# A change to a kernel

A Trainium2 kernel in Tile for eight cores. Each change is traced through the code before it is run; then its result is given, and at the end why.

## The inputs

From the reference program:

~~~python
kernel_name = 'mk_seq_postln_d1_jaxref_r4_94e149'
~~~

The reference program's inputs, by name, type and shape, before any split over the cores:

~~~text
L0_attn_x: bfloat16 [16, 1024, 256]
L0_attn_qW: bfloat16 [4, 64, 64]
L0_attn_qb: bfloat16 [4, 64]
L0_attn_kW: bfloat16 [4, 64, 64]
L0_attn_kb: bfloat16 [4, 64]
L0_attn_vW: bfloat16 [4, 64, 64]
L0_attn_vb: bfloat16 [4, 64]
L0_attn_oW: bfloat16 [4, 64, 64]
L0_attn_ob: bfloat16 [4, 64]
L0_attn_J: bfloat16 [256]
L0_ffn_router_w: bfloat16 [16, 256]
L0_ffn_correction_bias: bfloat16 [16]
L0_ffn_gate_w: bfloat16 [16, 256, 64]
L0_ffn_up_w: bfloat16 [16, 256, 64]
L0_ffn_down_w: bfloat16 [16, 64, 256]
L0_ffn_shared_gate_w: bfloat16 [512, 256]
L0_ffn_shared_up_w: bfloat16 [512, 256]
L0_ffn_shared_down_w: bfloat16 [256, 512]
~~~

## The kernel

This version passes the check below.

~~~python
import math
import numpy as np
import ml_dtypes
import concourse.bass as bass
import concourse.tile as tile
from concourse import mybir
BF = mybir.dt.bfloat16
F32 = mybir.dt.float32
I32 = mybir.dt.int32
AF = mybir.ActivationFunctionType
OP = mybir.AluOpType
AX = mybir.AxisListType
T = 1024
NB = 2
D = 256
def input_shard_spec():
    return {"L0_attn_x": (("core_a", "core_b", "hbm"), None, None)}
def _constants():
    f = np.zeros((128, 128 * (1 + 8 + 8 + 16) + 128), np.float32)
    ident = np.eye(128, dtype=np.float32)
    ns = np.zeros((128, 8, 128), np.float32)
    rb = np.zeros((128, 8, 128), np.float32)
    for i in range(8):
        for c in range(4):
            for d in range(16):
                ns[32 * c + d, i, 16 * i + d] = 1
                rb[16 * i + d, i, 32 * c + d] = 1
    ss = np.zeros((128, 4, 32), np.float32)
    sb = np.zeros((128, 4, 4, 128), np.float32)
    for g in range(4):
        for j in range(4):
            ss[32 * j + 16, g, 4 * g + j] = 1
            ss[32 * j + 16, g, 16 + 4 * g + j] = 1
            for q in range(4):
                sb[32 * q + 4 * g + j, q, g, 32 * j : 32 * j + 32] = 1
    return (
        np.concatenate(
            [ident, ns.reshape(128, -1), rb.reshape(128, -1), ss.reshape(128, -1), sb.reshape(128, -1)],
            axis=1,
        ).astype(ml_dtypes.bfloat16),
        ident,
    )
MIX = [[0, 1, 2, 3], [5, 0, 3, 6], [6, 7, 0, 1], [7, 2, 5, 0]]
BSIGN = np.array([[1, 1, 1, 1], [-1, 1, -1, 1], [-1, 1, 1, -1], [-1, -1, 1, 1]], np.float32)
def kernel(tc: tile.TileContext, ins: dict, outs: list) -> None:
    nc = tc.nc
    I = {k.replace("L0_", ""): v for k, v in ins.items()}
    x_in = I["attn_x"]
    out = outs[0]
    cb_np, id_np = _constants()
    cb_dram = nc.inline_tensor(cb_np, name="const_bf")
    id_dram = nc.inline_tensor(id_np, name="const_id")
    sg_dram = nc.inline_tensor(BSIGN, name="const_sign")
    from contextlib import ExitStack
    with ExitStack() as es:
        P1 = es.enter_context(tc.sbuf_pool(name="p1", bufs=1))
        P2 = es.enter_context(tc.sbuf_pool(name="p2", bufs=2))
        PP = es.enter_context(tc.sbuf_pool(name="pp", bufs=18))
        PB = es.enter_context(tc.tile_pool(name="big", bufs=3, space=bass.MemoryType.PSUM))
        PM = es.enter_context(tc.tile_pool(name="misc", bufs=2, space=bass.MemoryType.PSUM))
        DR = es.enter_context(tc.tile_pool(name="dram", bufs=2, space=bass.MemoryType.DRAM))
        def big():
            return PB.tile([128, 2, 512], F32, name="big")
        def misc():
            return PM.tile([128, 512], F32, name="misc")
        xtok = P1.tile([128, NB, 8, D], BF, name="xtok")
        for b in range(NB):
            for hf in range(2):
                (nc.sync if hf == 0 else nc.scalar).dma_start(
                    out=xtok[:, b, 4 * hf : 4 * hf + 4, :],
                    in_=x_in[b, 512 * hf : 512 * hf + 512, :].rearrange("(n p) c -> p n c", p=128),
                )
            if b == 0:
                const = P1.tile([128, cb_np.shape[1]], BF, name="const")
                nc.sync.dma_start(out=const[:], in_=cb_dram[:, :])
                wst = {}
                for m in ("k", "q", "v"):
                    wst[m] = P1.tile([128, 8, 64], BF, name="wst_" + m)
                    for hf in range(2):
                        (nc.scalar if hf == 0 else nc.gpsimd).dma_start(
                            out=wst[m][64 * hf : 64 * hf + 64, 0:4, :],
                            in_=I["attn_%sW" % m][:, :, :].rearrange("w d o -> d w o"),
                        )
                bst = P1.tile([4, 4, 64], BF, name="bst")
                for n, m in enumerate("qkvo"):
                    nc.gpsimd.dma_start(out=bst[:, n, :], in_=I["attn_%sb" % m][:, :])
                sgn = P1.tile([4, 4], F32, name="sgn")
                nc.gpsimd.dma_start(out=sgn[:], in_=sg_dram[:, :])
        ident = const[:, 0:128]
        o_ = 128
        NSEL = const[:, o_ : o_ + 1024].rearrange("p (i m) -> p i m", i=8)
        o_ += 1024
        RBC = const[:, o_ : o_ + 1024].rearrange("p (i m) -> p i m", i=8)
        o_ += 1024
        SSEL = const[:, o_ : o_ + 128].rearrange("p (g m) -> p g m", g=4)
        o_ += 128
        SBC = const[:, o_ : o_ + 2048].rearrange("p (q g m) -> p q g m", q=4, g=4)
        identf = P1.tile([128, 128], F32, name="identf")
        nc.sync.dma_start(out=identf[:], in_=id_dram[:, :])
        wq = P1.tile([128, 2, 4, 4, 32], BF, name="wq")
        wk = P1.tile([128, 2, 4, 4, 32], BF, name="wk")
        wv = P1.tile([128, 2, 4, 64], BF, name="wv")
        nc.gpsimd.memset(wk[:], 0.0)
        nc.gpsimd.memset(wq[:], 0.0)
        bl = P1.tile([4, 2, 4, 4, 32], BF, name="bl")
        nc.vector.memset(bl[:], 0.0)
        ones4 = P1.tile([4, 128], BF, name="ones4")
        nc.vector.memset(ones4[:], 1.0)
        V = [P1.tile([128, 8, 288], BF, name="V%d" % b) for b in range(NB)]
        for b in range(NB):
            nc.gpsimd.memset(V[b][:], 1.0)
        def build(m, dst, engs):
            nc.vector.tensor_scalar_mul(wst[m][:, 4:8, :], wst[m][:, 0:4, :], -1.0)
            n = 0
            for ci in range(4):
                h0 = 64 * (ci % 2)
                kc = ci // 2
                for co in range(4):
                    src = wst[m][h0 : h0 + 64, MIX[ci][co], :]
                    if m != "v":
                        s = src.rearrange("p (g d) -> p g d", g=4)
                        d = dst[h0 : h0 + 64, kc, :, co, 0:16]
                    else:
                        s = src
                        d = dst[h0 : h0 + 64, kc, co, :]
                    e = engs[n % len(engs)]
                    n += 1
                    if e is nc.scalar:
                        e.copy(d, s)
                    else:
                        e.tensor_copy(d, s)
        build("k", wk, [nc.vector, nc.scalar, nc.gpsimd])
        build("q", wq, [nc.vector, nc.scalar, nc.gpsimd])
        for co in range(4):
            nc.vector.tensor_scalar_mul(
                bl[:, :, :, co, 0:16],
                bst[:, 0:2, :].rearrange("p m (g d) -> p m g d", g=4),
                sgn[:, co : co + 1],
            )
        pb_ = misc()
        for m in range(2):
            for g in range(4):
                nc.tensor.matmul(
                    pb_[:, 4 * m + g : 4 * m + g + 1],
                    lhsT=bl[:, m, g, :, :].rearrange("p c d -> p (c d)"),
                    rhs=ones4[:, 0:1],
                    start=True,
                    stop=True,
                )
        bcol = P1.tile([128, 8], F32, name="bcol")
        nc.vector.tensor_copy(bcol[:], pb_[:, 0:8])
        blr = P1.tile([4, 2, 4, 64], BF, name="blr")
        for co in range(4):
            nc.vector.tensor_scalar_mul(blr[:, :, co, :], bst[:, 2:4, :], sgn[:, co : co + 1])
        pr_ = misc()
        nc.tensor.matmul(
            pr_[:], lhsT=ones4[:], rhs=blr[:].rearrange("p m c o -> p (m c o)"), start=True, stop=True
        )
        brow = P1.tile([128, 2, 256], F32, name="brow")
        nc.vector.tensor_copy(brow[:], pr_[:].rearrange("p (m o) -> p m o", m=2))
        xT = [P1.tile([128, 2, T], BF, name="xT%d" % b) for b in range(NB)]
        KT = [P1.tile([128, 4, T], BF, name="KT%d" % b) for b in range(NB)]
        QT = [P1.tile([128, 4, T], BF, name="QT%d" % b) for b in range(NB)]
        def xpose(b, hf, head):
            t = misc()
            tb = t[:].bitcast(BF).rearrange("p (k n) -> p k n", k=2)
            for i in range(4):
                for kc in range(2):
                    nc.tensor.transpose(
                        tb[:, kc, 128 * i : 128 * i + 128],
                        xtok[:, b, 4 * hf + i, 128 * kc : 128 * kc + 128],
                        ident,
                    )
            nc.vector.tensor_copy(xT[b][:, :, 512 * hf : 512 * hf + 512], tb)
        class Norm:
            pass
        def norm_begin(b, m, head):
            st = Norm()
            st.b, st.m, st.head = b, m, head
            st.qb = P1.tile([128, 8, 512], BF, name="qb")
            st.sq = P1.tile([128, 8, 512], BF, name="sq")
            st.w = wq if m == "q" else wk
            st.mi = 0 if m == "q" else 1
            return st
        def norm_proj(st, pair):
            t = big()
            for h in range(2):
                i = 2 * pair + h
                blk, g = i // 4, i % 4
                for kc in range(2):
                    nc.tensor.matmul(
                        t[:, h, :],
                        lhsT=st.w[:, kc, g, :, :].rearrange("p c d -> p (c d)"),
                        rhs=xT[st.b][:, kc, 512 * blk : 512 * blk + 512],
                        start=(kc == 0),
                        stop=(kc == 1),
                    )
            for h in range(2):
                i = 2 * pair + h
                g = i % 4
                col = bcol[:, 4 * st.mi + g : 4 * st.mi + g + 1]
                nc.vector.tensor_scalar_add(st.qb[:, i, :], t[:, h, :], col)
                if st.head:
                    nc.scalar.activation(st.sq[:, i, :], t[:, h, :], AF.Square, bias=col)
                else:
                    nc.gpsimd.tensor_tensor(st.sq[:, i, :], st.qb[:, i, :], st.qb[:, i, :], op=OP.mult)
        def newton(y, v, iters, pool, tag, last=None):
            sh = list(v.shape)
            vh = pool.tile(sh, F32, name=tag + "_vh")
            t = pool.tile(sh, F32, name=tag + "_t")
            nc.vector.tensor_scalar(
                y.bitcast(I32), v.bitcast(I32), -0.5, 1597463007.0, op0=OP.mult, op1=OP.add
            )
            nc.vector.tensor_scalar_mul(vh[:], v, -0.5)
            for k in range(iters):
                nc.vector.tensor_tensor(t[:], y, y, op=OP.mult)
                nc.vector.tensor_tensor(t[:], t[:], vh[:], op=OP.mult)
                dst = last if (last is not None and k == iters - 1) else y
                nc.vector.scalar_tensor_tensor(dst, t[:], 1.5, y, op0=OP.add, op1=OP.mult)
        def norm_sum(st):
            n2 = misc()
            for i in range(8):
                nc.tensor.matmul(n2[:], lhsT=NSEL[:, i, :], rhs=st.sq[:, i, :], start=(i == 0), stop=(i == 7))
            v = P1.tile([128, 512], F32, name="nv")
            y = P1.tile([128, 512], F32, name="ny")
            st.r = P1.tile([128, 512], BF, name="nr")
            nc.vector.tensor_scalar_add(v[:], n2[:], 1e-6)
            newton(y[:], v[:], 2, P1, "nn", last=st.r[:])
        def norm_mul(st, pair):
            t = big()
            dst = QT[st.b] if st.m == "q" else KT[st.b]
            for h in range(2):
                i = 2 * pair + h
                nc.tensor.matmul(t[:, h, :], lhsT=RBC[:, i, :], rhs=st.r[:], start=True, stop=True)
            for h in range(2):
                i = 2 * pair + h
                blk, g = i // 4, i % 4
                nc.vector.tensor_tensor(
                    dst[:, g, 512 * blk : 512 * blk + 512], st.qb[:, i, :], t[:, h, :], op=OP.mult
                )
        def vproj(b, pr):
            t = misc()
            for h in range(2):
                st = 2 * pr + h
                for kc in range(2):
                    nc.tensor.matmul(
                        t[:, 256 * h : 256 * h + 256],
                        lhsT=xT[b][:, kc, 128 * st : 128 * st + 128],
                        rhs=wv[:, kc, :, :].rearrange("p c o -> p (c o)"),
                        start=(kc == 0),
                        stop=(kc == 1),
                    )
            for h in range(2):
                st = 2 * pr + h
                nc.vector.tensor_tensor(
                    V[b][:, st, 0:272].rearrange("p (h d) -> p h d", d=17)[:, :, 0:16],
                    t[:, 256 * h : 256 * h + 256].rearrange("p (h d) -> p h d", d=16),
                    brow[:, 0, :].rearrange("p (h d) -> p h d", d=16),
                    op=OP.add,
                )
        def proj_pieces(b, head):
            ps = []
            ps.append(lambda: xpose(b, 0, head))
            ps.append(lambda: xpose(b, 1, head))
            for m in ("k", "q"):
                box = {}
                def beg(m=m, box=box):
                    box["s"] = norm_begin(b, m, head)
                    norm_proj(box["s"], 0)
                ps.append(beg)
                for pr in range(1, 4):
                    ps.append(lambda pr=pr, box=box: norm_proj(box["s"], pr))
                ps.append(lambda box=box: norm_sum(box["s"]))
                for pr in range(4):
                    ps.append(lambda pr=pr, box=box: norm_mul(box["s"], pr))
            for pr in range(4):
                ps.append(lambda pr=pr: vproj(b, pr))
            return ps
        pro = proj_pieces(0, True)
        for p in pro[:-4]:
            p()
        build("v", wv, [nc.gpsimd, nc.vector])
        for p in pro[-4:]:
            p()
        wo = P1.tile([128, 4, 256], BF, name="wo")
        wg = P1.tile([128, 2, 1536], BF, name="wg")
        wu = P1.tile([128, 2, 1536], BF, name="wu")
        wd = P1.tile([128, 12, 256], BF, name="wd")
        rw = P1.tile([128, 2, 16], F32, name="rw")
        cbias = P1.tile([128, 16], F32, name="cbias")
        def late_weights():
            ps = []
            def loads():
                nc.gpsimd.memset(wo[:], 0.0)
                ost = P1.tile([16, 4, 8, 64], BF, name="ost", tag="qb")
                for g in range(4):
                    nc.sync.dma_start(
                        out=ost[:, g, 0:4, :],
                        in_=I["attn_oW"][:, 16 * g : 16 * g + 16, :].rearrange("w d o -> d w o"),
                    )
                for kc in range(2):
                    for w, nm in ((wg, "gate"), (wu, "up")):
                        nc.sync.dma_start(
                            out=w[:, kc, 0:1024].rearrange("p (e h) -> p e h", e=16),
                            in_=I["ffn_%s_w" % nm][:, 128 * kc : 128 * kc + 128, :].rearrange("e p h -> p e h"),
                        )
                nc.sync.dma_start(
                    out=wd[:, 0:8, :],
                    in_=I["ffn_down_w"][:, :, :].rearrange("(k e) h c -> (e h) k c", e=2),
                )
                return ost
            box = {}
            def p0():
                box["ost"] = loads()
                sst = P1.tile([128, 3, 4, 256], BF, name="sst", tag="sq")
                nc.sync.dma_start(
                    out=sst[:, 0], in_=I["ffn_shared_gate_w"][:, :].rearrange("(n p) c -> p n c", p=128)
                )
                nc.sync.dma_start(
                    out=sst[:, 1], in_=I["ffn_shared_up_w"][:, :].rearrange("(n p) c -> p n c", p=128)
                )
                nc.sync.dma_start(
                    out=sst[:, 2].rearrange("p a c -> p (a c)").rearrange("p (n s) -> p n s", n=2),
                    in_=I["ffn_shared_down_w"][:, :].rearrange("(n p) s -> p n s", p=128),
                )
                rst = P1.tile([16, 256], BF, name="rst")
                nc.sync.dma_start(out=rst[:], in_=I["ffn_router_w"][:, :])
                cst = P1.tile([128, 16], BF, name="cst")
                nc.sync.dma_start(
                    out=cst[:], in_=I["ffn_correction_bias"][:].unsqueeze(0).partition_broadcast(128)
                    if False
                    else bass_bcast(I["ffn_correction_bias"], 128, 16)
                )
                box.update(sst=sst, rst=rst, cst=cst)
            ps.append(p0)
            def p1():
                ost = box["ost"]
                nc.gpsimd.tensor_scalar(ost[:, :, 4:8, :], ost[:, :, 0:4, :], -1.0, 0.0, op0=OP.mult, op1=OP.add)
                for ci in range(4):
                    for co in range(4):
                        nc.gpsimd.tensor_copy(
                            wo[32 * ci : 32 * ci + 16, :, 64 * co : 64 * co + 64], ost[:, :, MIX[ci][co], :]
                        )
                nc.gpsimd.tensor_copy(cbias[:], box["cst"][:])
            ps.append(p1)
            def tr(which, half):
                sst = box["sst"]
                t = misc()
                tb = t[:].bitcast(BF)
                if which < 2:
                    dst = (wg, wu)[which]
                    for kc in range(2):
                        for i in range(2):
                            n = 2 * half + i
                            nc.tensor.transpose(
                                tb[:, 256 * kc + 128 * i : 256 * kc + 128 * i + 128],
                                sst[:, which, n, 128 * kc : 128 * kc + 128],
                                ident,
                            )
                    nc.vector.tensor_copy(
                        dst[:, :, 1024 + 256 * half : 1024 + 256 * half + 256],
                        tb[:, 0:512].rearrange("p (k n) -> p k n", k=2),
                    )
                else:
                    src = sst[:, 2].rearrange("p a c -> p (a c)").rearrange("p (n s) -> p n s", n=2)
                    for i in range(2):
                        ch = 2 * half + i
                        for n in range(2):
                            nc.tensor.transpose(
                                tb[:, 256 * i + 128 * n : 256 * i + 128 * n + 128],
                                src[:, n, 128 * ch : 128 * ch + 128],
                                ident,
                            )
                    nc.vector.tensor_scalar_mul(
                        wd[:, 8 + 2 * half : 10 + 2 * half, :],
                        tb[:, 0:512].rearrange("p (k n) -> p k n", k=2),
                        0.5,
                    )
            for which in range(3):
                for half in range(2):
                    ps.append(lambda which=which, half=half: tr(which, half))
            def rt():
                t = misc()
                tb = t[:].bitcast(BF)
                for kc in range(2):
                    nc.tensor.transpose(
                        tb[:, 16 * kc : 16 * kc + 16], box["rst"][:, 128 * kc : 128 * kc + 128], ident[0:16, 0:16]
                    )
                nc.vector.tensor_copy(rw[:], tb[:, 0:32].rearrange("p (k e) -> p k e", k=2))
            ps.append(rt)
            return ps
        def bass_bcast(h, p, n):
            a = h[:]
            return bass.AP(tensor=a.tensor, offset=a.offset, ap=[[0, p], [1, n]])
        class Blk:
            pass
        def attn_units(b, t0, TB):
            nsc = 512 // TB
            U = 8 // nsc
            B = Blk()
            B.b, B.t0, B.TB = b, t0, TB
            B.P = {}
            B.O = P2.tile([128, 4, TB], BF, name="O")
            def unit(g, u):
                tl = [big(), big()]
                for s in range(nsc):
                    sc = nsc * u + s
                    for j in range(4):
                        nc.tensor.matmul(
                            tl[j // 2][:, j % 2, s * TB : (s + 1) * TB],
                            lhsT=KT[b][32 * j : 32 * j + 32, g, 128 * sc : 128 * sc + 128],
                            rhs=QT[b][32 * j : 32 * j + 32, g, t0 : t0 + TB],
                            start=True,
                            stop=True,
                        )
                for k in range(2):
                    p = PP.tile([128, 2, 512], BF, name="P")
                    nc.scalar.activation(p[:], tl[k][:], AF.Exp, scale=0.25)
                    B.P[(g, u, k)] = p
            def burst(g):
                av = misc()
                for sc in range(8):
                    u, s = sc // nsc, sc % nsc
                    for j in range(4):
                        h = 4 * j + g
                        nc.tensor.matmul(
                            av[32 * j : 32 * j + 32, 0:TB],
                            lhsT=V[b][:, sc, 17 * h : 17 * h + 32],
                            rhs=B.P[(g, u, j // 2)][:, j % 2, s * TB : (s + 1) * TB],
                            start=(sc == 0),
                            stop=(sc == 7),
                        )
                nc.vector.tensor_copy(B.O[:, g, :], av[:, 0:TB])
            B.units = [(g, u) for g in range(4) for u in range(U)]
            B.U = U
            B.unit, B.burst = unit, burst
            return B
        def post_pieces(B):
            b, t0, TB = B.b, B.t0, B.TB
            nq = TB // 128
            ps = []
            S = Blk()
            def sums():
                cs = misc()
                for q in range(nq):
                    for g in range(4):
                        nc.tensor.matmul(
                            cs[32 * q : 32 * q + 32, 0:128],
                            lhsT=SSEL[:, g, :],
                            rhs=B.O[:, g, 128 * q : 128 * q + 128],
                            start=(g == 0),
                            stop=(g == 3),
                        )
                S.rc = P2.tile([128, 128], BF, name="rc")
                with nc.allow_low_precision(reason="softmax denominators, used in bf16"):
                    nc.vector.reciprocal(S.rc[0 : 32 * nq, :], cs[0 : 32 * nq, 0:128])
                S.On = P1.tile([128, 4, TB], BF, name="On")
            ps.append(sums)
            def bc(g):
                t = misc()
                for q in range(nq):
                    nc.tensor.matmul(
                        t[:, 128 * q : 128 * q + 128],
                        lhsT=SBC[0 : 32 * nq, q, g, :],
                        rhs=S.rc[0 : 32 * nq, :],
                        start=True,
                        stop=True,
                    )
                nc.vector.tensor_tensor(S.On[:, g, :], B.O[:, g, :], t[:, 0:TB], op=OP.mult)
            for g in range(4):
                ps.append(lambda g=g: bc(g))
            def ln_stats(y, mv, i):
                st = P2.tile([128, 6], F32, name="bst6")
                nc.vector.bn_stats(st[:], y)
                nc.vector.bn_aggr(mv[:, i, :], st[:])
            def ln_rstd(mv, n, tag):
                v = P2.tile([128, n], F32, name=tag + "v")
                y = P2.tile([128, n], F32, name=tag + "y")
                nc.vector.tensor_scalar_add(v[:], mv[:, 0:n, 1], 1e-5)
                newton(y[:], v[:], 3, P2, tag)
                return y
            def oproj(pr):
                if pr == 0:
                    S.y = P1.tile([128, 4, 256], F32, name="y1", tag="qb")
                    S.mv = P2.tile([128, 4, 2], F32, name="mv1")
                n = min(2, nq)
                t = misc()
                for i in range(n):
                    tt = 2 * pr + i
                    xt = (t0 // 128) + tt
                    xb = P2.tile([128, 256], F32, name="xb")
                    nc.gpsimd.tensor_tensor(xb[:], xtok[:, b, xt, :], brow[:, 1, :], op=OP.add)
                    for g in range(4):
                        nc.tensor.matmul(
                            t[:, 256 * i : 256 * i + 256],
                            lhsT=S.On[:, g, 128 * tt : 128 * tt + 128],
                            rhs=wo[:, g, :],
                            start=(g == 0),
                            stop=(g == 3),
                        )
                    nc.vector.tensor_tensor(S.y[:, tt, :], t[:, 256 * i : 256 * i + 256], xb[:], op=OP.add)
                    ln_stats(S.y[:, tt, :], S.mv, tt)
            for pr in range(max(1, nq // 2)):
                ps.append(lambda pr=pr: oproj(pr))
            def ln1():
                S.x1 = P1.tile([128, 4, 256], F32, name="x1")
                r = ln_rstd(S.mv, nq, "l1")
                for tt in range(nq):
                    nc.vector.tensor_scalar(
                        S.x1[:, tt, :], S.y[:, tt, :], S.mv[:, tt, 0:1], r[:, tt : tt + 1],
                        op0=OP.subtract, op1=OP.mult,
                    )
            ps.append(ln1)
            FB = min(256, TB)
            for f in range(TB // FB):
                ps += ffn_pieces(S, b, t0 + f * FB, f * FB // 128, FB, ln_stats, ln_rstd)
            return ps
        blk_no = [0]
        def ffn_pieces(S, b, t0, tt0, FB, ln_stats, ln_rstd):
            nt = FB // 128
            nch = 512 // FB
            F = Blk()
            ps = []
            def xt():
                t = misc()
                for kc in range(2):
                    for i in range(nt):
                        nc.tensor.transpose(
                            t[:, FB * kc + 128 * i : FB * kc + 128 * i + 128],
                            S.x1[:, tt0 + i, 128 * kc : 128 * kc + 128],
                            identf[:],
                        )
                F.xb = P2.tile([128, 2, FB], BF, name="x1Tb")
                F.xf = P1.tile([128, 2, FB], F32, name="x1Tf", tag="ny")
                tv = t[:, 0 : 2 * FB].rearrange("p (k n) -> p k n", k=2)
                nc.vector.tensor_copy(F.xb[:], tv)
                nc.vector.tensor_copy(F.xf[:], tv)
                F.h = P2.tile([128, 12, FB], BF, name="h")
            ps.append(xt)
            def router():
                n = nt
                t = misc()
                for i in range(n):
                    for kc in range(2):
                        nc.tensor.matmul(
                            t[:, 16 * i : 16 * i + 16],
                            lhsT=F.xf[:, kc, 128 * i : 128 * i + 128],
                            rhs=rw[:, kc, :],
                            start=(kc == 0),
                            stop=(kc == 1),
                        )
                R = lambda nm, sh: P1.tile([128] + sh, F32, name="r_" + nm)
                G = nc.vector
                s = R("s", [n, 16])
                sb = R("sb", [n, 16])
                nc.scalar.activation(s[:].rearrange("p n e -> p (n e)"), t[:, 0 : 16 * n], AF.Exp, scale=-1.0)
                G.tensor_scalar_add(s[:], s[:], 1.0)
                G.reciprocal(s[:], s[:])
                G.tensor_tensor(sb[:], s[:], cbias[:].unsqueeze(1).to_broadcast([128, n, 16]), op=OP.add)
                q = sb[:].rearrange("p n (g e) -> p (n g) e", g=4)
                mx = R("mx", [4 * n, 2])
                sm = R("sm", [4 * n, 2])
                gs = R("gs", [4 * n])
                g2 = R("g2", [4 * n])
                G.tensor_tensor(mx[:], q[:, :, 0:2], q[:, :, 2:4], op=OP.max)
                G.tensor_tensor(sm[:], q[:, :, 0:2], q[:, :, 2:4], op=OP.add)
                G.tensor_tensor(gs[:], mx[:, :, 0], mx[:, :, 1], op=OP.add)
                G.tensor_tensor(g2[:], sm[:, :, 0], sm[:, :, 1], op=OP.max)
                G.tensor_tensor(gs[:], gs[:], g2[:], op=OP.max)
                gt = R("gt", [n, 4, 4])
                eq = R("eq", [n, 4, 4])
                gv = gs[:].rearrange("p (n g) -> p n g", g=4)
                other = gv.unsqueeze(2).to_broadcast([128, n, 4, 4])
                mine = gv.unsqueeze(3).to_broadcast([128, n, 4, 4])
                G.tensor_tensor(gt[:], other, mine, op=OP.is_gt)
                G.tensor_tensor(eq[:], other, mine, op=OP.is_equal)
                G.tensor_tensor(eq[:], eq[:], tri[:].unsqueeze(1).to_broadcast([128, n, 4, 4]), op=OP.mult)
                G.tensor_tensor(gt[:], gt[:], eq[:], op=OP.add)
                rk = R("rk", [n, 4])
                G.reduce_sum(rk[:], gt[:], axis=AX.X)
                G.tensor_scalar(rk[:], rk[:], 1.5, -1e30, op0=OP.is_gt, op1=OP.mult)
                mk = R("mk", [n, 16])
                G.tensor_tensor(
                    mk[:].rearrange("p n (g e) -> p n g e", g=4),
                    sb[:].rearrange("p n (g e) -> p n g e", g=4),
                    rk[:].unsqueeze(3).to_broadcast([128, n, 4, 4]),
                    op=OP.add,
                )
                t8 = R("t8", [n, 8])
                rep = R("rep", [n, 16])
                for i in range(n):
                    G.max(t8[:, i, :], mk[:, i, :])
                G.tensor_copy(t8[:, :, 4:8], t8[:, :, 0:4])
                for i in range(n):
                    G.match_replace(rep[:, i, :], t8[:, i, :], mk[:, i, :], 1e30)
                G.tensor_tensor(rep[:], rep[:], mk[:], op=OP.not_equal)
                G.tensor_tensor(s[:], s[:], rep[:], op=OP.mult)
                ws = R("ws", [n])
                G.reduce_sum(ws[:], s[:], axis=AX.X)
                G.tensor_scalar_add(ws[:], ws[:], 1e-20)
                G.reciprocal(ws[:], ws[:])
                G.tensor_scalar_mul(ws[:], ws[:], 0.5)
                G.tensor_tensor(s[:], s[:], ws[:].unsqueeze(2).to_broadcast([128, n, 16]), op=OP.mult)
                t2 = misc()
                for i in range(n):
                    nc.tensor.transpose(t2[0:16, 128 * i : 128 * i + 128], s[:, i, :], identf[:])
                ct = P2.tile([16, FB], BF, name="ct")
                G.tensor_copy(ct[:], t2[0:16, 0:FB])
                cd = DR.tile([16, 256], BF, name="cd")
                nc.sync.dma_start(out=cd[:, 0:FB], in_=ct[:])
                F.cb = P1.tile([128, 8, FB], BF, name="cb", tag="sq")
                a = cd[:, 0:FB]
                for e1 in range(2):
                    nc.sync.dma_start(
                        out=F.cb[64 * e1 : 64 * e1 + 64, :, :],
                        in_=bass.AP(
                            tensor=a.tensor, offset=a.offset + 256 * e1, ap=[[0, 64], [512, 8], [1, FB]]
                        ),
                    )
            ps.append(router)
            def chunk(c0):
                t = big()
                for half, w in ((0, wg), (1, wu)):
                    for i in range(nch):
                        c = c0 + i
                        for kc in range(2):
                            nc.tensor.matmul(
                                t[:, half, FB * i : FB * i + FB],
                                lhsT=w[:, kc, 128 * c : 128 * c + 128],
                                rhs=F.xb[:, kc, :],
                                start=(kc == 0),
                                stop=(kc == 1),
                            )
                th = P2.tile([128, 512], F32, name="th")
                a = P2.tile([128, 512], F32, name="a")
                nc.scalar.activation(th[:], t[:, 0, :], AF.Tanh, scale=0.5)
                nc.vector.scalar_tensor_tensor(a[:], th[:], 1.0, t[:, 0, :], op0=OP.add, op1=OP.mult)
                hv = F.h[:, c0 : c0 + nch, :].rearrange("p c n -> p (c n)")
                nc.vector.tensor_tensor(hv, a[:], t[:, 1, :], op=OP.mult)
                if c0 < 8:
                    nc.gpsimd.tensor_tensor(
                        hv, hv, F.cb[:, c0 : c0 + nch, :].rearrange("p c n -> p (c n)"), op=OP.mult
                    )
            for c0 in list(range(8, 12, nch)) + list(range(0, 8, nch)):
                ps.append(lambda c0=c0: chunk(c0))
            def down():
                t = misc()
                F.y = P1.tile([128, 2, 256], F32, name="y2", tag="nv")
                F.mv = P2.tile([128, 2, 2], F32, name="mv2")
                order = list(range(8, 12)) + list(range(8))
                for i in range(nt):
                    for n, c in enumerate(order):
                        nc.tensor.matmul(
                            t[:, 256 * i : 256 * i + 256],
                            lhsT=F.h[:, c, 128 * i : 128 * i + 128],
                            rhs=wd[:, c, :],
                            start=(n == 0),
                            stop=(n == 11),
                        )
                    nc.vector.tensor_tensor(
                        F.y[:, i, :], t[:, 256 * i : 256 * i + 256], S.x1[:, tt0 + i, :], op=OP.add
                    )
                    ln_stats(F.y[:, i, :], F.mv, i)
            ps.append(down)
            def fin():
                r = ln_rstd(F.mv, nt, "l2")
                o = P2.tile([128, nt, 256], BF, name="o")
                for i in range(nt):
                    nc.vector.tensor_scalar(
                        o[:, i, :], F.y[:, i, :], F.mv[:, i, 0:1], r[:, i : i + 1],
                        op0=OP.subtract, op1=OP.mult,
                    )
                every = DR.tile([128, 8, nt * 256], BF, name="every")
                with tc.collective(replica_groups=[list(range(8))], shared_outs=[every[:]], sems=1) as cc:
                    (recv,) = cc.sems
                    inc = cc.remote_dma_broadcast_einops(
                        every[:], o[:].rearrange("p n c -> p (n c)"), remote_sem=recv, repeat="R p f -> S p R f"
                    )
                    cc.wait_inc(recv, 16, acquire=[every[:]])
                dst = out[:, :, :].rearrange("(r b) t c -> b r t c", b=2)[b]
                for i in range(nt):
                    nc.sync.dma_start(
                        out=dst[:, t0 + 128 * i : t0 + 128 * i + 128, :].rearrange("r p c -> p r c"),
                        in_=every[:].rearrange("p r (n c) -> p r n c", n=nt)[:, :, i, :],
                    )
            ps.append(fin)
            return ps
        tri = P1.tile([128, 4, 4], F32, name="tri")
        nc.gpsimd.memset(tri[:], 0.0)
        for i in range(1, 4):
            nc.gpsimd.memset(tri[:, i, 0:i], 1.0)
        blocks = [(0, 0, 512), (0, 512, 512), (1, 0, 512), (1, 512, 512)]
        pend = late_weights() + proj_pieces(1, False)
        i1 = len(pend)
        prevB = None
        carry = None
        for (b, t0, TB) in blocks:
            if b == 1 and not getattr(nc, "_x", None):
                pass
            B = attn_units(b, t0, TB)
            if b == 1 or True:
                pass
            n = len(B.units)
            done = 0
            for k, (g, u) in enumerate(B.units):
                B.unit(g, u)
                if u == min(1, B.U - 1):
                    if g > 0:
                        B.burst(g - 1)
                    elif carry is not None:
                        carry.burst(3)
                        pend = post_pieces(carry) + pend
                        carry = None
                want = math.ceil(len(pend) * 1.0 / max(1, n - k - 1)) if pend else 0
                if carry is None:
                    for _ in range(want):
                        if pend:
                            pend.pop(0)()
            while pend:
                pend.pop(0)()
            carry = B
        carry.burst(3)
        for p in post_pieces(carry):
            p()
~~~

## The check

Each version is built for the chip and then run in the instruction-level simulator with its race detector on. The run must end, and the outputs must be finite and agree with the reference within bounds. A version can fail by a data race, a semaphore race, a deadlock, NaN or inf, wrong values, a read of memory that it has not written, or a refusal by the build. The simulator fills memory that was never written with NaN and refuses most reads of bytes that still belong to an earlier tile. Tile gives a tile its slot at its first write; tiles of one tag take their slots in the order in which the code first writes them, while other ready work may be reordered; a deadlock over slots is found when the kernel is built.

## Change 1, to the kernel above

~~~diff
--- before.py
+++ after.py
@@ -55,7 +55,7 @@
     with ExitStack() as es:
         P1 = es.enter_context(tc.sbuf_pool(name="p1", bufs=1))
         P2 = es.enter_context(tc.sbuf_pool(name="p2", bufs=2))
-        PP = es.enter_context(tc.sbuf_pool(name="pp", bufs=18))
+        PP = es.enter_context(tc.sbuf_pool(name="pp", bufs=16))
         PB = es.enter_context(tc.tile_pool(name="big", bufs=3, space=bass.MemoryType.PSUM))
         PM = es.enter_context(tc.tile_pool(name="misc", bufs=2, space=bass.MemoryType.PSUM))
         DR = es.enter_context(tc.tile_pool(name="dram", bufs=2, space=bass.MemoryType.DRAM))
@@ -64,28 +64,42 @@
         def misc():
             return PM.tile([128, 512], F32, name="misc")
         xtok = P1.tile([128, NB, 8, D], BF, name="xtok")
-        for b in range(NB):
-            for hf in range(2):
-                (nc.sync if hf == 0 else nc.scalar).dma_start(
-                    out=xtok[:, b, 4 * hf : 4 * hf + 4, :],
-                    in_=x_in[b, 512 * hf : 512 * hf + 512, :].rearrange("(n p) c -> p n c", p=128),
-                )
-            if b == 0:
-                const = P1.tile([128, cb_np.shape[1]], BF, name="const")
-                nc.sync.dma_start(out=const[:], in_=cb_dram[:, :])
-                wst = {}
-                for m in ("k", "q", "v"):
-                    wst[m] = P1.tile([128, 8, 64], BF, name="wst_" + m)
-                    for hf in range(2):
-                        (nc.scalar if hf == 0 else nc.gpsimd).dma_start(
-                            out=wst[m][64 * hf : 64 * hf + 64, 0:4, :],
-                            in_=I["attn_%sW" % m][:, :, :].rearrange("w d o -> d w o"),
-                        )
-                bst = P1.tile([4, 4, 64], BF, name="bst")
-                for n, m in enumerate("qkvo"):
-                    nc.gpsimd.dma_start(out=bst[:, n, :], in_=I["attn_%sb" % m][:, :])
-                sgn = P1.tile([4, 4], F32, name="sgn")
-                nc.gpsimd.dma_start(out=sgn[:], in_=sg_dram[:, :])
+        def load_x(b, hf, eng):
+            eng.dma_start(
+                out=xtok[:, b, 4 * hf : 4 * hf + 4, :],
+                in_=x_in[b, 512 * hf : 512 * hf + 512, :].rearrange("(n p) c -> p n c", p=128),
+            )
+        wst = {}
+        for m in ("k", "q", "v"):
+            wst[m] = P1.tile([128, 8, 64], BF, name="wst_" + m)
+        bst = P1.tile([4, 4, 64], BF, name="bst")
+        sgn = P1.tile([4, 4], F32, name="sgn")
+        const = P1.tile([128, cb_np.shape[1]], BF, name="const")
+        identf = P1.tile([128, 128], F32, name="identf")
+        def load_w(m, hf, eng):
+            eng.dma_start(
+                out=wst[m][64 * hf : 64 * hf + 64, 0:4, :],
+                in_=I["attn_%sW" % m][:, :, :].rearrange("w d o -> d w o"),
+            )
+        load_x(0, 0, nc.sync)
+        load_w("k", 0, nc.scalar)
+        load_w("k", 1, nc.scalar)
+        nc.sync.dma_start(out=const[:, 0:128], in_=cb_dram[:, 0:128])
+        load_x(0, 1, nc.sync)
+        load_w("q", 0, nc.scalar)
+        load_w("q", 1, nc.scalar)
+        for n, m in enumerate("qkvo"):
+            nc.sync.dma_start(out=bst[:, n, :], in_=I["attn_%sb" % m][:, :])
+        nc.scalar.dma_start(out=sgn[:], in_=sg_dram[:, :])
+        nc.sync.dma_start(out=const[:, 128:2176], in_=cb_dram[:, 128:2176])
+        load_w("v", 0, nc.scalar)
+        load_w("v", 1, nc.scalar)
+        nc.sync.dma_start(out=const[:, 2176:], in_=cb_dram[:, 2176:])
+        nc.sync.dma_start(out=identf[:], in_=id_dram[:, :])
+        load_x(1, 0, nc.sync)
+        load_x(1, 1, nc.sync)
+        epsc = P1.tile([128, 1], F32, name="epsc")
+        nc.vector.memset(epsc[:], 1e-6)
         ident = const[:, 0:128]
         o_ = 128
         NSEL = const[:, o_ : o_ + 1024].rearrange("p (i m) -> p i m", i=8)
@@ -95,8 +109,6 @@
         SSEL = const[:, o_ : o_ + 128].rearrange("p (g m) -> p g m", g=4)
         o_ += 128
         SBC = const[:, o_ : o_ + 2048].rearrange("p (q g m) -> p q g m", q=4, g=4)
-        identf = P1.tile([128, 128], F32, name="identf")
-        nc.sync.dma_start(out=identf[:], in_=id_dram[:, :])
         wq = P1.tile([128, 2, 4, 4, 32], BF, name="wq")
         wk = P1.tile([128, 2, 4, 4, 32], BF, name="wk")
         wv = P1.tile([128, 2, 4, 64], BF, name="wv")
@@ -107,8 +119,6 @@
         ones4 = P1.tile([4, 128], BF, name="ones4")
         nc.vector.memset(ones4[:], 1.0)
         V = [P1.tile([128, 8, 288], BF, name="V%d" % b) for b in range(NB)]
-        for b in range(NB):
-            nc.gpsimd.memset(V[b][:], 1.0)
         def build(m, dst, engs):
             nc.vector.tensor_scalar_mul(wst[m][:, 4:8, :], wst[m][:, 0:4, :], -1.0)
             n = 0
@@ -131,6 +141,8 @@
                         e.tensor_copy(d, s)
         build("k", wk, [nc.vector, nc.scalar, nc.gpsimd])
         build("q", wq, [nc.vector, nc.scalar, nc.gpsimd])
+        for b in range(NB):
+            nc.gpsimd.memset(V[b][:], 1.0)
         for co in range(4):
             nc.vector.tensor_scalar_mul(
                 bl[:, :, :, co, 0:16],
@@ -174,36 +186,39 @@
             nc.vector.tensor_copy(xT[b][:, :, 512 * hf : 512 * hf + 512], tb)
         class Norm:
             pass
-        def norm_begin(b, m, head):
+        def combo(st, i):
+            g = 2 * st.gp + i // 4
+            return g, "kq"[(i // 2) % 2], i % 2
+        def norm_begin(b, gp, head):
             st = Norm()
-            st.b, st.m, st.head = b, m, head
+            st.b, st.gp, st.head = b, gp, head
             st.qb = P1.tile([128, 8, 512], BF, name="qb")
             st.sq = P1.tile([128, 8, 512], BF, name="sq")
-            st.w = wq if m == "q" else wk
-            st.mi = 0 if m == "q" else 1
             return st
         def norm_proj(st, pair):
             t = big()
             for h in range(2):
-                i = 2 * pair + h
-                blk, g = i // 4, i % 4
+                g, m, blk = combo(st, 2 * pair + h)
+                w = wk if m == "k" else wq
                 for kc in range(2):
                     nc.tensor.matmul(
                         t[:, h, :],
-                        lhsT=st.w[:, kc, g, :, :].rearrange("p c d -> p (c d)"),
+                        lhsT=w[:, kc, g, :, :].rearrange("p c d -> p (c d)"),
                         rhs=xT[st.b][:, kc, 512 * blk : 512 * blk + 512],
                         start=(kc == 0),
                         stop=(kc == 1),
                     )
-            for h in range(2):
-                i = 2 * pair + h
-                g = i % 4
-                col = bcol[:, 4 * st.mi + g : 4 * st.mi + g + 1]
-                nc.vector.tensor_scalar_add(st.qb[:, i, :], t[:, h, :], col)
-                if st.head:
-                    nc.scalar.activation(st.sq[:, i, :], t[:, h, :], AF.Square, bias=col)
-                else:
-                    nc.gpsimd.tensor_tensor(st.sq[:, i, :], st.qb[:, i, :], st.qb[:, i, :], op=OP.mult)
+            g, m, blk = combo(st, 2 * pair)
+            mi = 1 if m == "k" else 0
+            col = bcol[:, 4 * mi + g : 4 * mi + g + 1]
+            qv = st.qb[:, 2 * pair : 2 * pair + 2, :]
+            sv = st.sq[:, 2 * pair : 2 * pair + 2, :]
+            if st.head:
+                nc.scalar.activation(qv, t[:], AF.Identity, bias=col)
+                nc.vector.tensor_tensor(sv, qv, qv, op=OP.mult)
+            else:
+                nc.vector.tensor_scalar_add(qv, t[:], col)
+                nc.gpsimd.tensor_tensor(sv, qv, qv, op=OP.mult)
         def newton(y, v, iters, pool, tag, last=None):
             sh = list(v.shape)
             vh = pool.tile(sh, F32, name=tag + "_vh")
@@ -221,23 +236,23 @@
             n2 = misc()
             for i in range(8):
                 nc.tensor.matmul(n2[:], lhsT=NSEL[:, i, :], rhs=st.sq[:, i, :], start=(i == 0), stop=(i == 7))
-            v = P1.tile([128, 512], F32, name="nv")
             y = P1.tile([128, 512], F32, name="ny")
             st.r = P1.tile([128, 512], BF, name="nr")
-            nc.vector.tensor_scalar_add(v[:], n2[:], 1e-6)
-            newton(y[:], v[:], 2, P1, "nn", last=st.r[:])
+            nc.scalar.activation(y[:], n2[:], AF.Ln, bias=epsc[:])
+            nc.scalar.activation(st.r[:], y[:], AF.Exp, scale=-0.5)
         def norm_mul(st, pair):
             t = big()
-            dst = QT[st.b] if st.m == "q" else KT[st.b]
             for h in range(2):
                 i = 2 * pair + h
                 nc.tensor.matmul(t[:, h, :], lhsT=RBC[:, i, :], rhs=st.r[:], start=True, stop=True)
-            for h in range(2):
-                i = 2 * pair + h
-                blk, g = i // 4, i % 4
-                nc.vector.tensor_tensor(
-                    dst[:, g, 512 * blk : 512 * blk + 512], st.qb[:, i, :], t[:, h, :], op=OP.mult
-                )
+            g, m, blk = combo(st, 2 * pair)
+            dst = KT[st.b] if m == "k" else QT[st.b]
+            nc.vector.tensor_tensor(
+                dst[:, g, :],
+                st.qb[:, 2 * pair : 2 * pair + 2, :].rearrange("p a n -> p (a n)"),
+                t[:].rearrange("p a n -> p (a n)"),
+                op=OP.mult,
+            )
         def vproj(b, pr):
             t = misc()
             for h in range(2):
@@ -258,30 +273,33 @@
                     brow[:, 0, :].rearrange("p (h d) -> p h d", d=16),
                     op=OP.add,
                 )
-        def proj_pieces(b, head):
+        def norm_pieces(b, gp, head):
             ps = []
-            ps.append(lambda: xpose(b, 0, head))
-            ps.append(lambda: xpose(b, 1, head))
-            for m in ("k", "q"):
-                box = {}
-                def beg(m=m, box=box):
-                    box["s"] = norm_begin(b, m, head)
-                    norm_proj(box["s"], 0)
-                ps.append(beg)
-                for pr in range(1, 4):
-                    ps.append(lambda pr=pr, box=box: norm_proj(box["s"], pr))
-                ps.append(lambda box=box: norm_sum(box["s"]))
-                for pr in range(4):
-                    ps.append(lambda pr=pr, box=box: norm_mul(box["s"], pr))
+            box = {}
+            def beg():
+                box["s"] = norm_begin(b, gp, head)
+                norm_proj(box["s"], 0)
+            ps.append(beg)
+            for pr in range(1, 4):
+                ps.append(lambda pr=pr: norm_proj(box["s"], pr))
+            ps.append(lambda: norm_sum(box["s"]))
             for pr in range(4):
-                ps.append(lambda pr=pr: vproj(b, pr))
+                ps.append(lambda pr=pr: norm_mul(box["s"], pr))
             return ps
-        pro = proj_pieces(0, True)
-        for p in pro[:-4]:
+        def v_pieces(b):
+            return [lambda pr=pr: vproj(b, pr) for pr in range(4)]
+        xpose(0, 0, True)
+        xpose(0, 1, True)
+        for p in norm_pieces(0, 0, True):
             p()
-        build("v", wv, [nc.gpsimd, nc.vector])
-        for p in pro[-4:]:
-            p()
+        early = [lambda: build("v", wv, [nc.gpsimd])] + v_pieces(0) + norm_pieces(0, 1, False)
+        def proj_b1():
+            return (
+                [lambda: xpose(1, 0, False), lambda: xpose(1, 1, False)]
+                + norm_pieces(1, 0, False)
+                + v_pieces(1)
+                + norm_pieces(1, 1, False)
+            )
         wo = P1.tile([128, 4, 256], BF, name="wo")
         wg = P1.tile([128, 2, 1536], BF, name="wg")
         wu = P1.tile([128, 2, 1536], BF, name="wu")
@@ -481,7 +499,7 @@
                 return y
             def oproj(pr):
                 if pr == 0:
-                    S.y = P1.tile([128, 4, 256], F32, name="y1", tag="qb")
+                    S.y = P1.tile([128, nq, 256], F32, name="y1")
                     S.mv = P2.tile([128, 4, 2], F32, name="mv1")
                 n = min(2, nq)
                 t = misc()
@@ -503,7 +521,7 @@
             for pr in range(max(1, nq // 2)):
                 ps.append(lambda pr=pr: oproj(pr))
             def ln1():
-                S.x1 = P1.tile([128, 4, 256], F32, name="x1")
+                S.x1 = P2.tile([128, nq, 256], F32, name="x1")
                 r = ln_rstd(S.mv, nq, "l1")
                 for tt in range(nq):
                     nc.vector.tensor_scalar(
@@ -531,7 +549,7 @@
                             identf[:],
                         )
                 F.xb = P2.tile([128, 2, FB], BF, name="x1Tb")
-                F.xf = P1.tile([128, 2, FB], F32, name="x1Tf", tag="ny")
+                F.xf = P1.tile([128, 2, FB], F32, name="x1Tf")
                 tv = t[:, 0 : 2 * FB].rearrange("p (k n) -> p k n", k=2)
                 nc.vector.tensor_copy(F.xb[:], tv)
                 nc.vector.tensor_copy(F.xf[:], tv)
@@ -608,7 +626,7 @@
                 G.tensor_copy(ct[:], t2[0:16, 0:FB])
                 cd = DR.tile([16, 256], BF, name="cd")
                 nc.sync.dma_start(out=cd[:, 0:FB], in_=ct[:])
-                F.cb = P1.tile([128, 8, FB], BF, name="cb", tag="sq")
+                F.cb = P1.tile([128, 8, FB], BF, name="cb")
                 a = cd[:, 0:FB]
                 for e1 in range(2):
                     nc.sync.dma_start(
@@ -645,7 +663,7 @@
                 ps.append(lambda c0=c0: chunk(c0))
             def down():
                 t = misc()
-                F.y = P1.tile([128, 2, 256], F32, name="y2", tag="nv")
+                F.y = P1.tile([128, 2, 256], F32, name="y2")
                 F.mv = P2.tile([128, 2, 2], F32, name="mv2")
                 order = list(range(8, 12)) + list(range(8))
                 for i in range(nt):
@@ -689,19 +707,18 @@
         nc.gpsimd.memset(tri[:], 0.0)
         for i in range(1, 4):
             nc.gpsimd.memset(tri[:, i, 0:i], 1.0)
-        blocks = [(0, 0, 512), (0, 512, 512), (1, 0, 512), (1, 512, 512)]
-        pend = late_weights() + proj_pieces(1, False)
-        i1 = len(pend)
-        prevB = None
+        blocks = [(b, t0, 256) for b in range(NB) for t0 in range(0, T, 256)]
         carry = None
-        for (b, t0, TB) in blocks:
-            if b == 1 and not getattr(nc, "_x", None):
-                pass
+        pend = []
+        for bi, (b, t0, TB) in enumerate(blocks):
             B = attn_units(b, t0, TB)
-            if b == 1 or True:
-                pass
+            if bi == 0:
+                pend = early
+                late = late_weights() + proj_b1()
+            if bi == 1:
+                pend = pend + late
             n = len(B.units)
-            done = 0
+            lim = [n, 3 * n][bi == 1]
             for k, (g, u) in enumerate(B.units):
                 B.unit(g, u)
                 if u == min(1, B.U - 1):
@@ -711,14 +728,16 @@
                         carry.burst(3)
                         pend = post_pieces(carry) + pend
                         carry = None
-                want = math.ceil(len(pend) * 1.0 / max(1, n - k - 1)) if pend else 0
-                if carry is None:
-                    for _ in range(want):
-                        if pend:
-                            pend.pop(0)()
-            while pend:
-                pend.pop(0)()
+                left = n - k - 1
+                if bi == 0:
+                    left = max(1, left - n // 2)
+                if bi in (1, 2):
+                    left += n * (3 - bi) * 0.7
+                want = math.ceil(len(pend) / max(1, left)) if carry is None else 0
+                for _ in range(want):
+                    if pend:
+                        pend.pop(0)()
             carry = B
         carry.burst(3)
-        for p in post_pieces(carry):
+        for p in pend + post_pieces(carry):
             p()
~~~

### Trace

1. The diff, in its order:
- `PP` goes from 18 to 16 slots (tag `P`).
- Loads: `load_x`, `load_w`, `const` in three column ranges, `identf` moved up, new `epsc` [128,1].
- The `memset` of `V[b]` moves below the two `build` calls.
- Norm: `combo` regroups K and Q by pair of head groups `gp`; `qb`, `sq`, `KT`, `QT` indices change; `newton` there becomes `Ln` then `Exp`.
- `proj_pieces` splits into `norm_pieces`, `v_pieces`, `early`, `proj_b1`.
- `y1`, `x1Tf`, `cb`, `y2` lose their shared tags; `x1` moves to `P2`.
- Blocks become eight of 256 columns; `pend` is refilled with `early` at `bi == 0` and `late` at `bi == 1`; the drain `while pend` at each block's end goes.

2. `const` ranges: 0:128 is `ident`; 128 + 1024 + 1024 = 2176 ends `RBC`; `SSEL` and `SBC` take 128 + 2048 and end at 4352 = 128 * 34. Every column is loaded once. `bst`, `sgn`, `identf` and all of `xtok` are loaded before the first reader, and `epsc` is set by `nc.vector.memset(epsc[:], 1e-6)`. Covered.

3. Does `combo` keep norms and data matched? i = 0..7 gives g = 2*gp + i//4, m = k,k,q,q, blk = 0,1. A pair shares g and m, so one `col` serves both halves, and `mi` = 1 for k matches `bst` order "qkvo" (q first). `norm_mul` writes `dst[:, g, :]`, 1024 columns, from two 512-column halves with blk 0 then 1. `NSEL[:, i, :]` and `RBC[:, i, :]` use the same i. The data agree.

4. Operands: `nc.scalar.activation(qv, t[:], AF.Identity, bias=col)` reads PSUM and writes SBUF. `tensor_tensor` in `norm_mul` has one PSUM input, `t`, which the Trainium skill's PSUM page allows (at most one for VectorE). The `gpsimd` multiply has only SBUF operands. `t` is written in two matmul groups in different banks of `big`, each [128,512] F32 = 2 KiB. `Ln` takes n2 + 1e-6, positive, then Exp(-0.5 * y) is the inverse root. Legal.

5. Do 16 `P` slots suffice? TB = 256 gives nsc = 2, U = 4. A group needs 4 units * 2 = 8 tiles. `burst(g-1)` is issued at u == 1, after two units of g: 8 + 4 = 12 live, under 16. The carried `burst(3)` at k = 1 of the next block is the same count. No slot cycle here.

6. Block 0 order: are `KT`/`QT` groups 2 and 3 written before unit (2,0) at k = 8? `early` has 1 + 4 + 9 = 14 pieces, and left = max(1, 15 - k - 8). k = 0: 14/7 gives 2; k = 1: 12/6 gives 2; k = 2: 10/5 gives 2; k = 5: 4/2 gives 2; k = 6: 2/1 gives 2, leaving none. Groups 2 and 3 are traced by k = 6. `build("v")` and the four `vproj` calls are gone by k = 2, ahead of `burst(0)` at k = 5. The moved `V` memset also precedes `vproj`. This closes.

7. Space: `y1` takes 2 KiB of its own, `x1Tf` 2, `cb` 4, `y2` 2. Against that, `nv` and the two `nn` tiles are gone (6 KiB), `PP` gives back 4, and `O` and `On` halve with TB. Growth is negative; no sum needed.

8. Block 1 order: who writes `wo`, `wg`, `wu`, `wd`, `rw` and `cbias` before their first reader? All six writers sit in pieces returned by `late_weights()`: `p0` runs `loads()` with `nc.gpsimd.memset(wo[:], 0.0)` and the DMAs into `wg`, `wu`, `wd`; `p1` copies into `wo` and `cbias`; `tr` completes `wg`, `wu`, `wd`; `rt` writes `rw`. Calling `late_weights()` at `bi == 0` only builds the list `late`; nothing in it is issued.

9. At `bi == 1`, `pend = pend + late`, with `pend` empty from step 6, so 33 pieces (9 + 24). k = 0: `carry` is block 0, so `... if carry is None else 0` pops none. k = 1: u == 1, g == 0, so `carry.burst(3)` then `pend = post_pieces(carry) + pend`. The 17 post pieces (sums, 4 bc, 1 oproj, ln1, xt, router, 6 chunks, down, fin) stand in front of `p0`.

10. Pops: left = 14 + 16 * 2 * 0.7 = 36.4 at k = 1, ceil(50/36.4) = 2: `sums`, `bc(0)`. k = 2: ceil(48/35.4) = 2: `bc(1)`, `bc(2)`. k = 3: ceil(46/34.4) = 2: `bc(3)`, `oproj(0)`. That piece issues the matmul with `rhs=wo[:, g, :]`. `p0` is the eighteenth piece; at two a trip it comes at k = 9, after `fin`.

11. Can scheduling repair this? Dependencies follow trace order: the memset of `wo` in `p0` is traced after the matmul, so it becomes a write behind that read, never a source for it. No earlier line writes `wo`. The same holds for `rw` and `cbias` in `router`, for `wg` and `wu` in `chunk`, and for `wd` in `down`. In the earlier version the drain at block 0's end issued `late_weights` before any `post_pieces`; both that drain and the initial `pend` are gone.

12. Remaining: `proj_b1` must finish before block 4. At `bi == 3`, left falls to 1 at k = 14, which empties `pend`. That part holds. `rc` has rows 0:64 written and rows 0:64 read, which also holds.

13. Weighing: one fault, certain on every schedule, since it lies in trace order. The first output projection of block 0 reads `wo` before any instruction has filled it, and the router and expert weights follow. NaN would come from the same bytes, but the read of unwritten memory is met first. The expected failure is a read of memory that was never written.

Verdict before the run: it reads memory that it has not written, or goes out of bounds (chance of passing: 3 in 100).

### Result

The version read memory that it had not written, or went out of bounds.

~~~text
concourse.bass_interp.WorkerFailure: Worker process crashed during simulation: 1 (exit code 1), 2 (exit code 1), 3 (exit code 1), 4 (exit code 1), 5 (exit code 1), 6 (exit code 1), 7 (exit code 1), 8 (exit code 1)
Worker 1 raised RuntimeError: Attempt to read data for sbuf tensor wo_296 (id: 35) accessed memory that's uninitialized
(The other workers' errors are in this exception's `raised`, and on stderr.)
~~~

## Trying a fix

Steps 8 to 11 found this fault: worker 1's uninitialized sbuf tensor `wo_296` is the `wo` of step 10's `rhs=wo[:, g, :]`. A repair must trace all nine `late_weights()` pieces before the first `post_pieces`; block 0's list, behind `early`, keeps the `qb` and `sq` order.

~~~diff
--- before.py
+++ after.py
@@ -714,6 +714,6 @@
             B = attn_units(b, t0, TB)
             if bi == 0:
-                pend = early
-                late = late_weights() + proj_b1()
+                pend = early + late_weights()
+                late = proj_b1()
             if bi == 1:
                 pend = pend + late
~~~

Block 0 now holds 14 + 9 = 23 pieces, popped 4, 4, 3, 3, 3, 3, 3 from k = 0 to 6, so every weight is written before block 1. V and groups 2 and 3 still come in time. `ost` and `sst` take `qb` and `sq` after the last `norm_mul`. The 24 pieces of `proj_b1` then spread over blocks 1 to 3 and end before block 4. The remaining risk is a second fault in the untested later blocks. Chance of passing: 87 in 100.

The patched version passed the check.

The run confirms that the order is cured and the later blocks hold in the simulator; it was not run on a chip. "A repair must trace all nine" before `post_pieces` is too strong: `sums` and `bc` read none of these weights, so placing the nine pieces between `bc(3)` and `oproj(0)` in block 1 would close the order too. The patch gives up spreading the weight pieces past block 0.

## Why change 1 failed

Dependencies come from the tile access history, built in the code's traced order, so outside a run-time loop a write that is traced after a read can never feed it. In the passing kernel `late_weights()` stood at the front of the initial `pend`, and the pops between block 0's units issued its pieces before the first `post_pieces`. A chip would be harmed as well (not run): the projection would use whatever bytes SBUF holds, and the router and expert weights are read early in the same way.

The trace in hindsight. The forecast was right, and by the true cause. Steps 8 to 11 decided it. Recounted, the 33 pieces at the start of block 1, 50 in all with the post pieces, `oproj(0)` at k = 3 and `p0` at k = 9 stand.

One sentence of step 11 is false: the drain at block 0's end did not issue `late_weights` in the earlier version. Its 33 pieces were popped 2, 2 and then one at each unit up to k = 30 of 32 units, with the nine of `late_weights()` gone by k = 6, so `while pend:` found the list empty. What protected the order was the place of those pieces in the initial `pend`, and the step's conclusion stands.

Step 7's sizes are right: `nq` is 2, so `y1` as [128, 2, 256] F32 takes 2 KiB. Its list omits `x1`, which goes from 4 KiB in `P1` to two slots of 2 KiB in `P2`, no growth, so the conclusion stands.

The result settles that the build accepted the failing kernel's space and slots. That run compared no output values, so it does not test the norm changes, but the patched version keeps those lines and passed.

To carry over. When a change moves pieces between work lists that are prepended and popped, find each tile's writers and check that their pieces are popped before the first reader's piece, since traced order decides what a read sees.
